# A change to a kernel

A Trainium2 kernel in raw Bass. Each change is traced through the code before it is run; then its result is given, and at the end why.

## The inputs

From the reference program:

~~~python
kernel_name = 'mk_flamingo_gated_d1_seqx_r4_4fb9d1'
~~~

The reference program's inputs, by name, type and shape:

~~~text
x: float32 [4, 1024, 256]
ctx_1024: float32 [4, 154, 256]
mask_BxS2_bk0: bool [4, 154]
g_xattn: float32 [1]
g_ffn: float32 [1]
L0_xattn_W_Q: float32 [256, 256]
L0_xattn_b_Q: float32 [256]
L0_xattn_W_K: float32 [256, 256]
L0_xattn_b_K: float32 [256]
L0_xattn_W_V: float32 [256, 256]
L0_xattn_b_V: float32 [256]
L0_xattn_W_O: float32 [256, 256]
L0_xattn_b_O: float32 [256]
L0_ffn_w_gate: int32 [768, 256]
L0_ffn_w_up: int32 [768, 256]
L0_ffn_w_down: int32 [256, 768]
~~~

## The kernel

This version passes the check below. Parts that the changes do not touch are left out, as marked.

~~~python
from contextlib import ExitStack
import concourse.bass as bass
from concourse import mybir
ALU = mybir.AluOpType
ACT = mybir.ActivationFunctionType
AX = mybir.AxisListType
F32 = mybir.dt.float32
F16 = mybir.dt.float16
I32 = mybir.dt.int32
U8 = mybir.dt.uint8
P = 128
EPS = 1e-5
WEIGHT_SCALE = 1.0 / 127.0
BATCH, SEQ, DIM = 4, 1024, 256
# ... lines 15 to 17 left out
HIDDEN = 768
CHUNK = 512
TILES = CHUNK // P
CHUNKS = BATCH * SEQ // CHUNK
PER_BATCH = SEQ // CHUNK
DT = DIM // P
HT = HIDDEN // P
# ... lines 25 to 39 left out
EXP_SCALE = 1.0 / (QK_SCALE * QK_SCALE * DH ** 0.5)
NARROW_MAX = 127.0
X_SCALE = 1024.0
# ... lines 43 to 46 left out
def flamingo_block(nc, x, ctx_t, mask, g_xattn, g_ffn, w_q, b_q, w_k, b_k, w_v, b_v, w_o, b_o,
# ... lines 48 to 50 left out
    with ExitStack() as ctx:
        def sb(name, shape, dtype=F32, stack=ctx):
            return stack.enter_context(nc.sbuf_tensor(name, shape, dtype))
        def sem(name, stack=ctx):
            return stack.enter_context(nc.semaphore(name))
        x_sb = sb("x_sb", [P, CHUNKS * TILES, DIM])
        ident = sb("ident", [P, P])
        ffn_gate = sb("ffn_gate", [P, 1])
        wi_gu = sb("wi_gu", [P, DT, 2, HIDDEN], I32)
        wi_d = sb("wi_d", [P, HT, DIM], I32)
        stats = sb("stats", [P, TILES, 6])
        mean_var = sb("mean_var", [P, TILES, 2])
        var_eps = sb("var_eps", [P, TILES])
        minus_half = sb("minus_half", [P, TILES])
        eps = sb("eps", [P, TILES])
# ... lines 66 to 71 stand in the diff
        narrow_flag = sb("narrow_flag", [1, 1], I32)
# ... lines 73 to 85 stand in the diff
                             mean_var, var_eps, eps, minus_half, rstd, xh, xh_t)
def first(n):
    return isinstance(n, int) and n == 0
def inverse_deviation(pool, n, stats_done, pool_step, var_eps, mean_var, eps, minus_half, rstd):
    pool.wait_ge(stats_done, n + 1)
    pool.tensor_tensor(var_eps[:], mean_var[:, :, 1], eps[:], ALU.add).then_inc(pool_step, 1)
    pool.wait_ge(pool_step, 2 * n + 1)
    pool.tensor_tensor(rstd[:], var_eps[:], minus_half[:], ALU.pow).then_inc(pool_step, 1)
def row_stats(dve, n, x_sb, stats, mean_var, stats_step, stats_done, normed, waiter):
    if not first(n):
        dve.wait_ge(normed, n)
    for t in range(TILES):
        last = dve.bn_stats(stats[:, t, :], x_sb[:, (TILES * n + t) % (TILES * CHUNKS), :])
    last.then_inc(stats_step, 1)
    dve.wait_ge(stats_step, n + 1)
    dve.tensor_copy(waiter[:], stats[:, 0, 0:1])
    for t in range(TILES):
        last = dve.bn_aggr(mean_var[:, t, :], stats[:, t, :])
    last.then_inc(stats_done, 1)
def normalise_rows(dve, n, x_sb, xh, mean_var, rstd, pool_step, xt_psum, normed):
    dve.wait_ge(pool_step, 2 * n + 2)
    if not first(n):
        dve.wait_ge(xt_psum, DT * n)
    for t in range(TILES):
        last = dve.tensor_scalar(xh[:, t, :], x_sb[:, TILES * n + t, :], mean_var[:, t, 0:1],
# ... lines 111 to 117 stand in the diff
    def a_sem(name):
        return sem(name, st)
    wq = a_sb("wq", [P, DT, DIM])
# ... lines 121 to 130 left out
    ctx2 = a_sb("ctx2", [P, DT, BATCH, 2, KEYS])
    mask_u8 = a_sb("mask_u8", [P, BATCH, KEYS], U8)
# ... lines 133 to 153 left out
    w_wide = a_sb("w_wide", [P, 2])
    ones_col = a_sb("ones_col", [P, 1])
    w_count = a_sb("w_count", [1, 1])
# ... lines 157 to 164 left out
    mx_bank = [bank(f"mx_bank{i}") for i in range(3)]
    st_bank = [bank(f"st_bank{i}") for i in range(2)]
# ... lines 167 to 204 left out
    xt_psum = a_sem("xt_psum")
    xt_sb = a_sem("xt_sb")
# ... lines 207 to 215 left out
    mxt_sb = a_sem("mxt_sb")
    max_stacked = a_sem("max_stacked")
    w_converted = a_sem("w_converted")
# ... lines 219 to 224 stand in the diff
    pv_psum = a_sem("pv_psum")
    pv_sb = a_sem("pv_sb")
    nt_psum = a_sem("nt_psum")
    rec_done = a_sem("rec_done")
    att_done = a_sem("att_done")
    at_psum = a_sem("at_psum")
# ... lines 231 to 240 stand in the diff
    def all_chunks(engine, chunk):
        with engine.Fori(0, BATCH - 1) as b:
            for j in range(PER_BATCH):
                chunk(b * PER_BATCH + j, b, j)
        for j in range(PER_BATCH):
            chunk((BATCH - 1) * PER_BATCH + j, BATCH - 1, j)
# ... lines 247 to 250 left out
    def peeled(b):
        return isinstance(b, int)
    with nc.Block() as block:
        @block.sync
        def _(sp):
# ... lines 256 to 259 left out
            sp.dma_start(wk[:], rows(w_k)).then_inc(k_params, 16)
            for t in range(DT):
                sp.dma_start(ctx2[:, t, :, 0, :], keys_t[:, t]).then_inc(k_params, 16)
            sp.dma_start(bk[:], b_k).then_inc(k_params, 16)
            sp.dma_start(wq[:], rows(w_q)).then_inc(q_params, 16)
            sp.dma_start(bq[:], b_q).then_inc(q_params, 16)
            sp.dma_start(x_sb[:, TILES:2 * TILES, :], x_rows[:, TILES:2 * TILES, :]).then_inc(x_second, 16)
            def bounce_q(n, parity, i, t):
                part, done, bounced = ((q_hi, q_hi_done, q_hi_bounced), (q_lo, q_lo_done, q_lo_bounced))[i]
                sp.wait_ge(done, DT * n + t + 1)
                sp.dma_start(q_scratch[parity, i, P * t:P * t + P, :], part[:, t, :]).then_inc(bounced[t], 16)
            def stack_half(n, parity, t):
                for block_row, i, bounced in ((0, 0, q_hi_bounced), (32, 0, q_hi_bounced), (64, 1, q_lo_bounced)):
                    sp.wait_ge(bounced[t], 16 * n + 16)
                    sp.dma_start(q_stack[block_row:block_row + 32, parity, HALF_PAIRS * t:HALF_PAIRS * (t + 1), :],
                                 q_scratch[parity, i, P * t:P * t + P, :].rearrange("(a d) n -> d a n", d=32)
                                 ).then_inc(q_stacked[t], 16)
            def stack_q(n, parity):
                bounce_q(n, parity, 0, 0)
                bounce_q(n, parity, 1, 0)
                bounce_q(n, parity, 0, 1)
                stack_half(n, parity, 0)
                bounce_q(n, parity, 1, 1)
                stack_half(n, parity, 1)
# ... lines 284 to 308 left out
            sp.dma_start(wv[:], rows(w_v)).then_inc(v_params, 16)
# ... lines 310 to 315 left out
            stack_half(0, 0, 0)
            bounce_q(0, 0, 0, 1)
            bounce_q(0, 0, 1, 1)
            for block_row, i in ((0, 0), (32, 1), (64, 0)):
                stack_k(1, block_row, i)
            stack_half(0, 0, 1)
            sp.dma_start(wo[:], rows(w_o)).then_inc(o_params, 16)
            sp.dma_start(bv[:], b_v).then_inc(o_params, 16)
            for g, gate in enumerate((g_xattn, g_ffn)):
                sp.dma_start(gates[:, g:g + 1], wide(gate).broadcast_to([P, 1])).then_inc(gate_params, 16)
            sp.dma_start(bo[:], wide(b_o).broadcast_to([P, DIM])).then_inc(gate_params, 16)
            sp.dma_start(x_sb[:, 2 * TILES:3 * TILES, :], x_rows[:, 2 * TILES:3 * TILES, :]).then_inc(x_third, 16)
            sp.wait_ge(v_step, 4)
            sp.wait_ge(v_fixed, 4)
            sp.wait_ge(zeroed, 2)
# ... lines 331 to 338 stand in the diff
            sp.dma_start(wi_d[:], rows(w_down_t)).then_inc(weights_loaded, 16)
            def chunk(c, b, j):
                moves_v = j == PER_BATCH - 1 and not peeled(b)
# ... lines 342 to 344 left out
                if not (peeled(b) and j == PER_BATCH - 1):
# ... lines 346 to 348 left out
                if not peeled(b):
                    stack_q(c + 2, j)
            all_chunks(sp, chunk)
        @block.gpsimd
        def _(pool):
            pool.dma_start(mask_u8[:], mask.unsqueeze(0).broadcast_to([P, BATCH, KEYS])).then_inc(mask_loaded, 16)
            pool.memset(ident[:], 0.0).then_inc(pool_init, 1)
            pool.memset(minus_half[:], -0.5).then_inc(pool_init, 1)
            pool.memset(eps[:], EPS).then_inc(pool_init, 1)
# ... lines 358 to 369 left out
            for r in range(2):
                pool.dma_start(k_stack[MAX_ROW + r:MAX_ROW + r + 1, :, :, :, r * KEYS:r * KEYS + KEYS]
                               .rearrange("q t b a k -> q (t b a) k"),
                               unit_row[0:1, :].unsqueeze(1).broadcast_to([1, BATCH * PAIRS, KEYS])).then_inc(fixed_rows, 16)
            pool.dma_start(q_stack[MASK_ROW:MASK_ROW + 1, :, :, :].rearrange("q s a n -> q (s a) n"),
                           mask_ones[0:1, :].unsqueeze(1).broadcast_to([1, 2 * PAIRS, CHUNK])).then_inc(fixed_rows, 16)
# ... lines 376 to 386 left out
            def normalise_x(n):
                pool.wait_ge({1: x_second, 2: x_third}.get(n, x_rest) if isinstance(n, int) else x_rest, 16)
                pool.wait_ge(pool_step, 2 * n + 2)
                pool.wait_ge(xt_psum, DT * n)
                rows_n = x_sb[:, bass.ds(TILES * (0 if isinstance(n, int) and n == CHUNKS else n), TILES), :]
                pool.tensor_tensor(xh[:], rows_n,
                                   mean_var[:, :, 0:1].broadcast_to([P, TILES, DIM]), ALU.subtract).then_inc(centred, 1)
                pool.wait_ge(centred, n)
                pool.tensor_tensor(xh[:], xh[:], rstd[:].unsqueeze(2).broadcast_to([P, TILES, DIM]),
                                   ALU.mult).then_inc(normed, 1)
# ... lines 397 to 427 left out
            pool.wait_ge(weights_loaded, 48)
            pool.tensor_copy(w_gu16[:], wi_gu[:]).then_inc(w_converted, 1)
            pool.tensor_copy(w_d16[:], wi_d[:]).then_inc(w_converted, 1)
            with pool.Fori(0, CHUNKS - 3) as c:
                prepare(c + 3)
            inverse_deviation(pool, CHUNKS, stats_done, pool_step, var_eps, mean_var, eps, minus_half, rstd)
            normalise_x(CHUNKS)
        @block.scalar
        def _(act):
            act.sem_inc(exp_done, CREDIT["exp_done"])
            act.sem_inc(pv_sb, CREDIT["pv_sb"])
# ... lines 439 to 441 left out
            act.wait_ge(params_ready, 2)
            def xt_copy(n, t):
# ... lines 444 to 450 stand in the diff
                    act.wait_ge(q_hi_bounced[t], 16 * n)
                act.activation(q_hi[:, t, :], work[t][:, :], ACT.Identity, bias=bq[:, t:t + 1]).then_inc(q_hi_done, 1)
            def exp_tile(c, i):
# ... lines 454 to 457 left out
                act.activation(probs[0:n, i % (2 * ST_PER_GROUP), :], st_bank[i % 2][0:n, :], ACT.Exp,
                               scale=EXP_SCALE).then_inc(exp_done, 1)
            def pv_copy(c, g):
                act.wait_ge(pv_psum, GROUPS * c + (g + 1 + CREDIT["pv_psum"]))
                act.wait_ge(nt_psum, GROUPS * c + (g - 1 + CREDIT["nt_psum"]))
                act.copy(ou[:, g % 2, :], pv_bank[:, :]).then_inc(pv_sb, 1)
            def at_copy(c, t):
                act.wait_ge(at_psum, DT * c + (t + 1 + CREDIT["at_psum"]))
                act.wait_ge(o_psum, 2 * c + CREDIT["o_psum"])
                act.copy(att_t[:, t, :], (work[1], mx_bank[2])[t][:, :]).then_inc(at_sb, 1)
            def prepare_q(n):
                for t in range(DT):
                    xt_copy(n, t)
                for t in range(DT):
                    q_copy(n, t)
            def v_copies(b):
                for part, (tile, r) in enumerate(PV_PARTS):
# ... lines 475 to 477 left out
                    act.activation(v_all[0:m, b, :, part, 0, :], heads, ACT.Copy,
                                   scale=head_rows[0:m, r:r + 1] if tile == 1 else 1.0).then_inc(v_step, 1)
            def mask_rows_of(t):
                act.wait_ge(mask_step, 4)
                act.wait_ge(k_zeroed, 1)
                for b in range(BATCH):
                    last = act.copy(k_stack[MASK_ROW:MASK_ROW + 1, t, b, :, :].rearrange("q a (r k) -> q (a r) k", r=2),
# ... lines 485 to 487 left out
            prepare_q(0)
            mask_rows_of(1)
            act.wait_ge(pool_init, 7)
# ... lines 491 to 501 stand in the diff
            act.activation(att_gate[:], gates[:, 0:1], ACT.Tanh).then_inc(gates_tanh, 1)
            act.activation(ffn_gate[:], gates[:, 1:2], ACT.Tanh).then_inc(gates_tanh, 1)
            for t in range(DT):
                last = act.copy(bv_wide[:, t, :], bv[:, t:t + 1].broadcast_to([P, P]))
            last.then_inc(bv_ready, 1)
            act.wait_ge(gates_tanh, 2)
            act.activation(wo[:], wo[:], ACT.Copy, scale=att_gate[:, 0:1]).then_inc(wo_ready, 1)
# ... lines 509 to 511 left out
            def chunk(c, b, j):
# ... lines 513 to 517 left out
                last_chunk = peeled(b) and j == PER_BATCH - 1
                if not peeled(b):
                    for t in range(DT):
# ... lines 521 to 526 stand in the diff
                    exp_tile(c + 1, 0)
                    exp_tile(c + 1, 1)
                if not peeled(b):
                    q_copy(c + 2, 1)
                if not last_chunk:
# ... lines 532 to 537 stand in the diff
            all_chunks(act, chunk)
        @block.vector
        def _(dve):
            dve.sem_inc(mx_reduced, CREDIT["mx_reduced"])
            dve.sem_inc(x1_done, CREDIT["x1_done"])
            def chunk_stats(n):
                row_stats(dve, n, x_sb, stats, mean_var, stats_step, stats_done, normed, waiter)
            def chunk_norm(n):
                normalise_rows(dve, n, x_sb, xh, mean_var, rstd, pool_step, xt_psum, normed)
            dve.wait_ge(x_first, 16)
            chunk_stats(0)
# ... lines 549 to 551 left out
            dve.tensor_reduce(some_valid[:], mask_f[:], AX.X, ALU.min).then_inc(mask_step, 1)
            dve.wait_ge(mask_step, 2)
            dve.tensor_scalar(some_valid[:], some_valid[:], -QK_SCALE, QK_SCALE, ALU.mult, ALU.add).then_inc(mask_step, 1)
# ... lines 555 to 560 left out
            def split_k(t):
# ... lines 562 to 572 left out
                dve.tensor_tensor(k_lo[:, t], k_f[:, t], k_hi[:, t], ALU.subtract).then_inc(k_split, 1)
            def q_low(n, t):
# ... lines 575 to 577 left out
                dve.scalar_tensor_tensor(q_lo[:, t, :], work[t][:, :], bq[:, t:t + 1], q_hi[:, t, :],
                                         ALU.add, ALU.subtract).then_inc(q_lo_done, 1)
# ... lines 580 to 584 left out
            def max_tile(n, m):
# ... lines 586 to 588 left out
                dve.wait_ge(mx_psum, MX * n + m + 1)
                dve.tensor_reduce(neg_max[:, t, 2 * p:2 * p + 2],
                                  mx_bank[m % 3][:, 0:PAIR_KEYS].rearrange("q (r k) -> q r k", r=2),
                                  AX.X, ALU.max, negate=True).then_inc(mx_reduced, 1)
            def max_copy(n):
# ... lines 594 to 596 left out
                dve.tensor_scalar(neg_max_t[:, :], mx_bank[0][0:HEADS, :], 1.0 / MAX_UNIT, None,
                                  ALU.mult).then_inc(mxt_sb, 1)
            def normalise(c, g):
# ... lines 600 to 605 left out
                dve.tensor_tensor(dst, src[:, :, :, 0, :], rec[:, g % 2].unsqueeze(3).broadcast_to([P, TILES, 4, DH]),
                                  ALU.mult).then_inc(att_done, 1)
# ... lines 608 to 613 left out
            for m in range(MX):
                max_tile(0, m)
                if m in Q1_LOW_AT:
                    q_low(1, Q1_LOW_AT.index(m))
# ... lines 618 to 620 left out
            dve.scalar_tensor_tensor(bo[:], bo[:], att_gate[:, 0:1], pv_bank[:, 0:DIM], ALU.mult,
                                     ALU.add).then_inc(bo_ready, 1)
            dve.wait_ge(x_third, 16)
            chunk_stats(2)
            def chunk(c, b, j):
                last_chunk = peeled(b) and j == PER_BATCH - 1
                if last_chunk:
                    dve.wait_ge(weights_loaded, 48)
                    dve.tensor_reduce(w_top[:, 0:1], wi_gu[:].rearrange("p t w n -> p (t w n)"), AX.X,
                                      ALU.max, apply_absolute_value=True)
                    dve.tensor_reduce(w_top[:, 1:2], wi_d[:].rearrange("p t n -> p (t n)"), AX.X,
# ... lines 632 to 641 stand in the diff
                            max_tile(c + 1, m)
                    if g >= 2:
                        normalise(c, g - 2)
                if not last_chunk:
                    max_copy(c + 1)
                normalise(c, 2)
                if not peeled(b):
                    dve.wait_ge(x_rest, 16)
# ... lines 650 to 656 stand in the diff
        @block.tensor
        def _(pe):
            pe.sem_inc(pv_psum, CREDIT["pv_psum"])
            pe.sem_inc(nt_psum, CREDIT["nt_psum"])
            pe.sem_inc(at_psum, CREDIT["at_psum"])
            pe.sem_inc(o_psum, CREDIT["o_psum"])
            def x_transposes(n, t):
# ... lines 664 to 670 stand in the diff
                for k in range(DT):
                    last = pe.matmul(work[t][:, :], wq[:, k, P * t:P * t + P], xh_t[:, k, :],
                                     start=(k == 0), stop=(k == DT - 1))
                last.then_inc(q_psum, 1)
            def max_scores(n, b, parity, m):
                t, p = max_place(m)
                if m % (MX // DT) == 0:
                    pe.wait_ge(q_stacked[m // (MX // DT)], 16 * STACK_DMAS * (n + 1))
                    if m == 0 and not first(n):
                        pe.wait_ge(mxt_sb, n)
                before = m - 3 if m >= 3 else (MX - 2, MX - 1, MX - 3)[m] - MX
                pe.wait_ge(mx_reduced, MX * n + (before + 1 + CREDIT["mx_reduced"]))
                pe.matmul(mx_bank[m % 3][:, 0:PAIR_KEYS], q_stack[0:MAX_ROW, parity, p, P * t:P * t + P],
                          k_stack[0:MAX_ROW, p // HALF_PAIRS, b, p % HALF_PAIRS, :], start=True, stop=True).then_inc(mx_psum, 1)
            def max_transposes(n):
                pe.wait_ge(mx_reduced, MX * n + (MX + CREDIT["mx_reduced"]))
# ... lines 687 to 689 left out
            def scores(c, b, parity, i):
                if i == 0:
                    pe.wait_ge(max_stacked, 16 * 2 * (c + 1))
                tile, p = i % 3, i // 3
                m = TILE_ROWS[tile]
                pe.wait_ge(exp_done, ST_PER_CHUNK * c + (i - 1 + CREDIT["exp_done"]))
                pe.matmul(st_bank[i % 2][0:m, :], k_stack[:, p // HALF_PAIRS, b, p % HALF_PAIRS, ROWS * tile:ROWS * tile + m],
                          q_stack[:, parity, p, :], start=True, stop=True).then_inc(st_psum, 1)
# ... lines 698 to 713 left out
            def norm_transposes(c, g):
                pe.wait_ge(pv_sb, GROUPS * c + (g + 1 + CREDIT["pv_sb"]))
                for i in range(TILES):
                    last = pe.transpose(nt_bank[g][:, P * i:P * i + P], ou[:, g % 2, P * i:P * i + P], ident[:])
                last.then_inc(nt_psum, 1)
            def att_transposes(c, t):
                pe.wait_ge(att_done, GROUPS * c + 2 * t + 2)
                for i in range(TILES):
                    last = pe.transpose((work[1], mx_bank[2])[t][:, P * i:P * i + P], att[:, i, P * t:P * t + P], ident[:])
                last.then_inc(at_psum, 1)
            def out_project(c, u, k):
                if k:
                    pe.wait_ge(at_sb, DT * c + DT)
                for i in range(2):
                    q0 = P * (2 * u + i)
                    last = pe.matmul(work[u][:, DIM * i:DIM * i + DIM], att_t[:, k, q0:q0 + P], wo[:, k, :],
# ... lines 730 to 737 stand in the diff
                    keys = ctx2[:, :, b, :, :].rearrange("p t r k -> p t (r k)")
                    for k in range(DT):
                        last = pe.matmul(v_banks[tile][0:m, 0:DIM], keys[:, k, ROWS * tile:ROWS * tile + m], wv[:, k, :],
                                         start=(k == 0), stop=(k == DT - 1))
                    last.then_inc(v_psum, 1)
            def k_project(t):
                for half in range(2):
                    if t:
                        pe.wait_ge(k_step, half + 1)
                    for k in range(DT):
                        last = pe.matmul(st_bank[half][:, 0:PAIR_KEYS], wk[:, k, P * t:P * t + P],
                                         ctx2[:, k, 2 * half:2 * half + 2, 0, :], start=(k == 0), stop=(k == DT - 1))
                    last.then_inc(k_psum, 1)
            def first_maxes(m0, m1):
                for m in range(m0, m1):
                    if m % (MX // DT) == 0:
                        pe.wait_ge(k_stacked[m // (MX // DT)], 16 * K_STACK_DMAS)
                        pe.wait_ge(mask_rows, m // (MX // DT) + 1)
                    max_scores(0, 0, 0, m)
# ... lines 757 to 759 left out
            for t in range(DT):
                x_transposes(0, t)
# ... lines 762 to 767 left out
            v_project(0)
            v_project(1)
            pe.wait_ge(fixed_rows, 16 * FIXED_ROW_DMAS)
            first_maxes(0, 9)
# ... lines 772 to 787 stand in the diff
            for k in range(DT):
                last = pe.matmul(pv_bank[:, 0:DIM], bv_wide[:, k, :], wo[:, k, :], start=(k == 0), stop=(k == DT - 1))
            last.then_inc(bo_psum, 1)
            max_transposes(0)
            for i in range(ST_PER_GROUP):
                scores(0, 0, 0, i)
            pe.wait_ge(mxt_sb, 1)
            pe.wait_ge(bo_ready, 1)
            pe.wait_ge(zeroed, 3)
            def chunk(c, b, j):
# ... lines 798 to 807 stand in the diff
                    def maxes(count):
                        for _ in range(count):
                            if order and not last_chunk:
                                max_scores(n, nb, nj, order.pop(0))
                    for s in range(2):
                        scores(c, b, j, i + 2 * s)
                        maxes(1)
                        scores(c, b, j, i + 2 * s + 1)
# ... lines 816 to 818 left out
                    scores(c, b, j, i + 4)
                    maxes(1)
                    scores(c, b, j, i + 5)
# ... lines 822 to 825 left out
                    maxes(MX)
                values(c, b, GROUPS - 1, 0)
                if not last_chunk:
# ... lines 829 to 831 left out
                if not peeled(b):
                    for t in range(DT):
                        x_transposes(c + 2, t)
                att_transposes(c, 0)
                values(c, b, GROUPS - 1, 1)
# ... lines 837 to 850 stand in the diff
                    pe.wait_ge(q_lo_done, DT * (c + 2) + 1)
# ... lines 852 to 862 stand in the diff
                    scores(n, nb, nj, 5)
                out_project(c, 1, 1)
            all_chunks(pe, chunk)
def feed_forward(nc, st, sb, sem, out_rows, x_sb, ident, ffn_gate, wi_gu, wi_d, stats, mean_var,
                 var_eps, eps, minus_half, rstd, xh, xh_t):
    def f_sb(name, shape, dtype=F32):
        return sb(name, shape, dtype, st)
    def f_sem(name):
        return sem(name, st)
    w_gu = f_sb("w_gu", [P, DT, 2, HIDDEN])
    w_d = f_sb("w_d", [P, HT, DIM])
    waiter = f_sb("f_waiter", [P, 1])
    silu = f_sb("silu", [P, 2, CHUNK])
    hidden = f_sb("hidden", [P, 2, HT, CHUNK])
# ... lines 877 to 879 left out
    xt_bank = [bank(f"xt_bank{i}") for i in range(2)]
# ... lines 881 to 888 left out
    xt_psum = f_sem("f_xt_psum")
    xt_sb = f_sem("f_xt_sb")
# ... lines 891 to 904 left out
    with nc.Block() as block:
        @block.sync
        def _(sp):
# ... lines 908 to 912 left out
            sp.wait_ge(stored, 16 * CHUNKS)
        @block.gpsimd
        def _(pool):
            pool.sem_inc(pool_step, 2)
            with pool.Fori(0, CHUNKS - 1) as c:
                inverse_deviation(pool, c + 1, stats_done, pool_step, var_eps, mean_var, eps, minus_half, rstd)
# ... lines 919 to 928 stand in the diff
                    act.wait_ge(gate_psum, HT * c + h + 1)
                    if not (first(c) and h < 2):
                        act.wait_ge(hidden_done, HT * c + h - 1)
# ... lines 932 to 934 left out
        def _(dve):
            dve.sem_inc(y_done, Y_CREDIT)
            for done in (stats_step, stats_done, normed):
                dve.sem_inc(done, 1)
            dve.tensor_scalar(w_d[:], wi_d[:], WEIGHT_SCALE, None, ALU.mult).then_inc(w_ready, 1)
            def chunk_stats(n):
                row_stats(dve, n, x_sb, stats, mean_var, stats_step, stats_done, normed, waiter)
            def chunk_norm(n):
                normalise_rows(dve, n, x_sb, xh, mean_var, rstd, pool_step, xt_psum, normed)
            def residual(c, u):
                dve.wait_ge(down_psum, 2 * c + u + 1)
                rows = x_sb[:, bass.ds(TILES * c + 2 * u, 2), :]
                dve.scalar_tensor_tensor(rows, down_bank[u][:, :].rearrange("q (t d) -> q t d", t=2),
                                         ffn_gate[:, 0:1], rows, ALU.mult, ALU.add).then_inc(y_done, 1)
            def chunk(c, parity):
                last_chunk = isinstance(c, int) and c == CHUNKS - 1
# ... lines 951 to 953 left out
                for h in range(HT):
                    dve.wait_ge(up_psum, HT * c + h + 1)
                    dve.wait_ge(silu_done, HT * c + h + 1)
                    dve.tensor_tensor(hidden[:, parity, h, :], up_bank[h % 2][:, :], silu[:, h % 2, :],
                                      ALU.mult).then_inc(hidden_done, 1)
# ... lines 959 to 966 left out
        def _(pe):
            pe.wait_ge(w_ready, 2)
            def x_transposes(n):
                if not first(n):
                    pe.wait_ge(normed, n + 1)
                for t in range(DT):
                    if not first(n):
                        pe.wait_ge(xt_sb, DT * n)
                    for i in range(TILES):
                        last = pe.transpose(xt_bank[t][:, P * i:P * i + P], xh[:, i, P * t:P * t + P], ident[:])
                    last.then_inc(xt_psum, 1)
            def gate_up(c, h):
                if not (first(c) and h < 2):
                    pe.wait_ge(hidden_done, HT * c + h - 1)
                for which, (banks, done) in enumerate(((gate_bank, gate_psum), (up_bank, up_psum))):
                    for k in range(DT):
                        last = pe.matmul(banks[h % 2][:, :], w_gu[:, k, which, P * h:P * h + P], xh_t[:, k, :],
                                         start=(k == 0), stop=(k == DT - 1))
                    last.then_inc(done, 1)
            def down(c, parity, u):
                pe.wait_ge(hidden_done, HT * c + HT)
                pe.wait_ge(y_done, 2 * c + (u - 1 + Y_CREDIT))
                for i in range(2):
                    q0 = P * (2 * u + i)
                    for h in range(HT):
# ... lines 992 to 998 stand in the diff
                    gate_up(c, h)
                    if h == 1 and not first(c):
                        for u in range(2):
                            down(c - 1, 1 - parity, u)
                if isinstance(c, int) and c == CHUNKS - 1:
                    for u in range(2):
                        down(c, parity, u)
                else:
# ... lines 1007 to 1020 stand in the diff
    h_lo = f_sb("h_lo", [P, 2, HT, CHUNK], F16)
    out_gate = f_sb("out_gate", [P, 1])
    def bank(name):
        return st.enter_context(nc.psum_tensor("n_" + name, [P, 512], F32))
    xt_bank = [bank(f"xt_bank{i}") for i in range(2)]
# ... lines 1026 to 1033 left out
    xt_psum = f_sem("xt_psum")
    xt_hi_done = f_sem("xt_hi_done")
    xt_lo_done = f_sem("xt_lo_done")
# ... lines 1037 to 1041 left out
    h_lo_done = f_sem("h_lo_done")
# ... lines 1043 to 1046 left out
    def loop(engine, chunk):
# ... lines 1048 to 1051 left out
        chunk(CHUNKS - 1, (CHUNKS - 1) % 2)
    with nc.Block() as block:
        @block.sync
        def _(sp):
# ... lines 1056 to 1060 left out
            sp.wait_ge(stored, 16 * CHUNKS)
        @block.gpsimd
        def _(pool):
            pool.sem_inc(pool_step, 2)
            with pool.Fori(0, CHUNKS - 1) as c:
# ... lines 1066 to 1071 stand in the diff
                    act.wait_ge(xt_psum, DT * n + t + 1)
                    if not (isinstance(n, int) and n < 2) and t == 0:
                        act.wait_ge(up_psum, HT * (n - 1))
                    act.activation(xt_hi[:, parity, t, :], xt_bank[t][:, :], ACT.Copy, scale=X_SCALE).then_inc(xt_hi_done, 1)
            def high(c, parity, h):
                act.wait_ge(hidden_done, HT * c + h + 1)
# ... lines 1078 to 1084 stand in the diff
                    if not (first(c) and h < 2):
                        act.wait_ge(hidden_done, HT * c + h - 1)
                    act.activation(silu[:, h % 2, :], gate_bank[h % 2][:, :], ACT.Silu,
                                   scale=WEIGHT_SCALE / X_SCALE).then_inc(silu_done, 1)
                    if h >= 1:
                        high(c, parity, h - 1)
                    if h == 2 and not (isinstance(c, int) and c == CHUNKS - 1):
                        x_high(c + 1, 1 - parity)
                high(c, parity, HT - 1)
            loop(act, chunk)
        @block.vector
        def _(dve):
# ... lines 1097 to 1102 stand in the diff
                normalise_rows(dve, n, x_sb, xh, mean_var, rstd, pool_step, xt_psum, normed)
            def x_low(n, parity):
                for t in range(DT):
                    dve.wait_ge(xt_hi_done, DT * n + t + 1)
                    dve.scalar_tensor_tensor(xt_lo[:, parity, t, :], xt_bank[t][:, :], X_SCALE, xt_hi[:, parity, t, :],
                                             ALU.mult, ALU.subtract).then_inc(xt_lo_done, 1)
            def low(c, parity, h):
                dve.wait_ge(h_hi_done, HT * c + h + 1)
                dve.tensor_tensor(h_lo[:, parity, h, :], hidden[:, h % 2, :], h_hi[:, parity, h, :],
                                  ALU.subtract).then_inc(h_lo_done, 1)
            def residual(c, u):
                dve.wait_ge(down_psum, 2 * c + u + 1)
# ... lines 1115 to 1122 stand in the diff
                    dve.wait_ge(up_psum, HT * c + h + 1)
                    dve.wait_ge(silu_done, HT * c + h + 1)
                    if not (first(c) and h < 2):
                        dve.wait_ge(h_lo_done, HT * c + h - 1)
# ... lines 1127 to 1133 stand in the diff
                    if h == 1 and not last_chunk:
                        chunk_norm(c + 1)
                    if h in (3, 4) and not first(c):
                        residual(c - 1, h - 3)
                    if h == 2 and not last_chunk:
                        x_low(c + 1, 1 - parity)
                low(c, parity, HT - 1)
                if last_chunk:
# ... lines 1142 to 1145 left out
        def _(pe):
            def x_transposes(n):
                if not first(n):
                    pe.wait_ge(normed, n + 1)
                for t in range(DT):
                    if not first(n):
                        pe.wait_ge(xt_lo_done, DT * n)
                    for i in range(TILES):
                        last = pe.transpose(xt_bank[t][:, P * i:P * i + P], xh[:, i, P * t:P * t + P], ident[:])
                    last.then_inc(xt_psum, 1)
            def gate_up(c, parity, h):
                if not (first(c) and h < 2):
                    pe.wait_ge(hidden_done, HT * c + h - 1)
                for which, (banks, done) in enumerate(((gate_bank, gate_psum), (up_bank, up_psum))):
                    for part in (xt_hi, xt_lo):
                        for k in range(DT):
                            last = pe.matmul(banks[h % 2][:, :], w_gu[:, k, which, P * h:P * h + P], part[:, parity, k, :],
# ... lines 1163 to 1179 stand in the diff
                pe.wait_ge(xt_lo_done, DT * c + DT)
                for h in range(HT):
                    gate_up(c, parity, h)
                    if h == 2 and not last_chunk:
                        x_transposes(c + 1)
                    if h in (1, 2) and not first(c):
                        down(c - 1, 1 - parity, h - 1)
                if last_chunk:
# ... lines 1188 to 1221 left out
~~~

## The check

Each version is built for the chip and then run in the instruction-level simulator with its race detector on. The run must end, and the outputs must be finite and agree with the reference within bounds. A version can fail by a data race, a semaphore race, a deadlock, NaN or inf, wrong values, a read of memory that it has not written, or a refusal by the build. The simulator fills memory that was never written with NaN and refuses most reads of bytes that still belong to an earlier tile.

## Change 1, to the kernel above

~~~diff
--- before.py
+++ after.py
@@ -66,6 +66,8 @@
         rstd = sb("rstd", [P, TILES])
         xh = sb("xh", [P, TILES, DIM])
         xh_t = sb("xh_t", [P, DT, CHUNK])
+        xt_hi = sb("xt_hi", [P, 2, DT, CHUNK], F16)
+        xt_lo = sb("xt_lo", [P, 2, DT, CHUNK], F16)
         weights_loaded = sem("weights_loaded")
         w_gu16 = sb("w_gu16", [P, DT, 2, HIDDEN], F16)
         w_d16 = sb("w_d16", [P, HT, DIM], F16)
@@ -73,13 +75,13 @@
         with ExitStack() as att_stack:
             attention(nc, att_stack, sb, sem, x_rows, x_sb, ident, ffn_gate, wi_gu, wi_d, stats,
                       mean_var, var_eps, eps, minus_half, rstd, xh, xh_t, weights_loaded,
-                      w_gu16, w_d16, narrow_flag, ctx_t, mask, g_xattn, g_ffn, w_q, b_q, w_k, b_k, w_v, b_v, w_o, b_o,
+                      w_gu16, w_d16, narrow_flag, xt_hi, xt_lo, ctx_t, mask, g_xattn, g_ffn, w_q, b_q, w_k, b_k, w_v, b_v, w_o, b_o,
                       w_gate_t, w_up_t, w_down_t)
         narrow = nc.values_load(narrow_flag[0:1, 0:1], min_val=0, max_val=1)
         with nc.If(narrow != 0):
             with ExitStack() as ffn_stack:
                 feed_forward_narrow(nc, ffn_stack, sb, sem, out_rows, x_sb, ident, ffn_gate, w_gu16, w_d16,
-                                    stats, mean_var, var_eps, eps, minus_half, rstd, xh)
+                                    stats, mean_var, var_eps, eps, minus_half, rstd, xh, xt_hi, xt_lo)
         with nc.Else():
             with ExitStack() as ffn_stack:
                 feed_forward(nc, ffn_stack, sb, sem, out_rows, x_sb, ident, ffn_gate, wi_gu, wi_d, stats,
@@ -111,7 +113,8 @@
                                  rstd[:, t:t + 1], ALU.subtract, ALU.mult)
     last.then_inc(normed, 1)
 def attention(nc, st, sb, sem, x_rows, x_sb, ident, ffn_gate, wi_gu, wi_d, stats, mean_var, var_eps,
-              eps, minus_half, rstd, xh, xh_t, weights_loaded, w_gu16, w_d16, narrow_flag, ctx_t, mask, g_xattn, g_ffn,
+              eps, minus_half, rstd, xh, xh_t, weights_loaded, w_gu16, w_d16, narrow_flag,
+              xt_hi, xt_lo, ctx_t, mask, g_xattn, g_ffn,
               w_q, b_q, w_k, b_k, w_v, b_v, w_o, b_o, w_gate_t, w_up_t, w_down_t):
     def a_sb(name, shape, dtype=F32):
         return sb(name, shape, dtype, st)
@@ -219,6 +222,9 @@
     wide_found = a_sem("wide_found")
     wide_counted = a_sem("wide_counted")
     narrow_set = a_sem("narrow_set")
+    next_sb = a_sem("next_sb")
+    next_hi_done = a_sem("next_hi_done")
+    next_lo_done = a_sem("next_lo_done")
     st_psum = a_sem("st_psum")
     exp_done = a_sem("exp_done")
     v_ready = [a_sem(f"v_ready{g}") for g in range(GROUPS)]
@@ -231,10 +237,12 @@
     at_sb = a_sem("at_sb")
     o_psum = a_sem("o_psum")
     x1_done = a_sem("x1_done")
+    xt_bank = mx_bank[1:]
+    next_bank = st_bank
     nt_bank = [work[0], work[1], work[0], mx_bank[1]]
     v_banks = [st_bank[0], st_bank[1], pv_bank]
     MX = TILES * PAIRS
-    Q1_LOW_AT = (25, 29)
+    Q1_LOW_AT = (14, 18)
     MX_STEPS = [0, 10, 21, MX]
     CREDIT = {"mx_reduced": 3, "exp_done": 2, "pv_psum": 2, "pv_sb": 2, "nt_psum": 2, "at_psum": DT,
               "o_psum": 2, "x1_done": 2}
@@ -331,8 +339,13 @@
             for g in range(GROUPS):
                 sp.dma_start(v_cur[0:ROWS, 2 * g:2 * g + 2, :, :, :],
                              v_all[0:ROWS, 0, 2 * g:2 * g + 2, :, :, :]).then_inc(v_ready[g], 16)
-            stack_q(1, 1)
+            bounce_q(1, 1, 0, 0)
+            bounce_q(1, 1, 1, 0)
+            bounce_q(1, 1, 0, 1)
+            stack_half(1, 1, 0)
+            bounce_q(1, 1, 1, 1)
             stack_max(0, 0)
+            stack_half(1, 1, 1)
             sp.dma_start(x_sb[:, 3 * TILES:, :], x_rows[:, 3 * TILES:, :]).then_inc(x_rest, 16)
             sp.dma_start(wi_gu[:, :, 0, :], rows(w_gate_t)).then_inc(weights_loaded, 16)
             sp.dma_start(wi_gu[:, :, 1, :], rows(w_up_t)).then_inc(weights_loaded, 16)
@@ -444,7 +457,7 @@
                 act.wait_ge(xt_psum, DT * n + t + 1)
                 if not first(n):
                     act.wait_ge(q_psum, DT * n)
-                act.copy(xh_t[:, t, :], mx_bank[1 + t][:, :]).then_inc(xt_sb, 1)
+                act.copy(xh_t[:, t, :], xt_bank[t][:, :]).then_inc(xt_sb, 1)
             def q_copy(n, t):
                 act.wait_ge(q_psum, DT * n + t + 1)
                 if not first(n):
@@ -491,11 +504,8 @@
             act.wait_ge(v_fixed, 1)
             v_copies(0)
             v_copies(1)
-            for t in range(DT):
-                xt_copy(1, t)
+            prepare_q(1)
             v_copies(2)
-            for t in range(DT):
-                q_copy(1, t)
             v_copies(3)
             act.wait_ge(gate_params, 48)
             act.wait_ge(o_params, 32)
@@ -521,6 +531,10 @@
                         xt_copy(c + 2, t)
                 at_copy(c, 0)
                 pv_copy(c, GROUPS - 1)
+                if last_chunk:
+                    for t in range(DT):
+                        act.wait_ge(xt_psum, DT * CHUNKS + t + 1)
+                        act.activation(xt_hi[:, 0, t, :], next_bank[t][:, :], ACT.Copy, scale=X_SCALE).then_inc(next_hi_done, 1)
                 if not peeled(b):
                     q_copy(c + 2, 0)
                 if not last_chunk:
@@ -532,6 +546,9 @@
                     exp_tile(c + 1, 2)
                     exp_tile(c + 1, 3)
                 at_copy(c, 1)
+                if last_chunk:
+                    for t in range(DT):
+                        act.copy(xh_t[:, t, :], next_bank[t][:, :]).then_inc(next_sb, 1)
                 if not last_chunk:
                     exp_tile(c + 1, 4)
                     exp_tile(c + 1, 5)
@@ -632,10 +649,6 @@
                                       ALU.max, apply_absolute_value=True).then_inc(wide_found, 1)
                     dve.wait_ge(wide_found, 1)
                     dve.tensor_scalar(w_wide[:], w_top[:], NARROW_MAX, None, ALU.is_gt).then_inc(wide_found, 1)
-                    dve.wait_ge(wide_counted, 1)
-                    dve.tensor_reduce(w_count[:], mx_bank[0][0:1, 0:2], AX.X, ALU.max).then_inc(narrow_set, 1)
-                    dve.wait_ge(narrow_set, 1)
-                    dve.tensor_scalar(narrow_flag[:], w_count[:], 0.0, None, ALU.is_equal).then_inc(narrow_set, 1)
                 for g in range(1, GROUPS):
                     if not last_chunk:
                         for m in range(MX_STEPS[g - 1], MX_STEPS[g]):
@@ -650,7 +663,17 @@
                     chunk_stats(c + 3)
                     for t in range(DT):
                         q_low(c + 2, t)
+                if last_chunk:
+                    dve.wait_ge(wide_counted, 1)
+                    dve.tensor_reduce(w_count[:], mx_bank[0][0:1, 0:2], AX.X, ALU.max).then_inc(narrow_set, 1)
+                    dve.wait_ge(narrow_set, 1)
+                    dve.tensor_scalar(narrow_flag[:], w_count[:], 0.0, None, ALU.is_equal).then_inc(narrow_set, 1)
                 normalise(c, 3)
+                if last_chunk:
+                    for t in range(DT):
+                        dve.wait_ge(next_hi_done, t + 1)
+                        dve.scalar_tensor_tensor(xt_lo[:, 0, t, :], next_bank[t][:, :], X_SCALE, xt_hi[:, 0, t, :],
+                                                 ALU.mult, ALU.subtract).then_inc(next_lo_done, 1)
                 for u in range(2):
                     residual(c, u)
             all_chunks(dve, chunk)
@@ -664,7 +687,7 @@
                 if t == 0:
                     pe.wait_ge(normed, n + 1)
                 for i in range(TILES):
-                    last = pe.transpose(mx_bank[1 + t][:, P * i:P * i + P], xh[:, i, P * t:P * t + P], ident[:])
+                    last = pe.transpose((next_bank if isinstance(n, int) and n == CHUNKS else xt_bank)[t][:, P * i:P * i + P], xh[:, i, P * t:P * t + P], ident[:])
                 last.then_inc(xt_psum, 1)
             def q_project(n, t):
                 pe.wait_ge(xt_sb, DT * n + DT)
@@ -730,8 +753,8 @@
                                      start=(k == 0 and i == 0), stop=bool(k), skip_group_check=True)
                 if k:
                     last.then_inc(o_psum, 1)
-            def v_project(b):
-                for tile in range(3):
+            def v_project(b, tiles=range(3)):
+                for tile in tiles:
                     m = TILE_ROWS[tile]
                     if b:
                         pe.wait_ge(v_step, 4 * (b - 1) + (1, 3, 4)[tile])
@@ -772,16 +795,18 @@
             pe.wait_ge(mx_reduced, 9 + CREDIT["mx_reduced"])
             for t in range(DT):
                 x_transposes(1, t)
-            v_project(2)
             pe.wait_ge(xt_sb, 2 * DT)
             pe.wait_ge(q_lo_done, DT)
-            first_maxes(9, 16)
+            first_maxes(9, 12)
             q_project(1, 0)
-            first_maxes(16, 22)
+            first_maxes(12, 16)
             q_project(1, 1)
-            first_maxes(22, 27)
-            v_project(3)
-            first_maxes(27, MX)
+            first_maxes(16, 19)
+            for b in range(2, BATCH):
+                for tile in range(3):
+                    v_project(b, [tile])
+                    first_maxes(19 + 2 * (3 * (b - 2) + tile), 21 + 2 * (3 * (b - 2) + tile))
+            first_maxes(31, MX)
             pe.wait_ge(v_step, 4 * BATCH)
             pe.wait_ge(bv_ready, 1)
             pe.wait_ge(wo_ready, 1)
@@ -798,10 +823,6 @@
                 n, nb, nj = c + 1, (b if j == 0 else b + 1), 1 - j
                 last_chunk = peeled(b) and j == PER_BATCH - 1
                 for g in range(1, GROUPS):
-                    if last_chunk and g == 2:
-                        pe.wait_ge(wide_found, 2)
-                        pe.matmul(mx_bank[0][0:1, 0:2], ones_col[:], w_wide[:], start=True,
-                                  stop=True).then_inc(wide_counted, 1)
                     i = ST_PER_GROUP * g
                     m0, m1 = MX_STEPS[g - 1], MX_STEPS[g]
                     order = list(range(m0, m1))
@@ -837,14 +858,20 @@
                 if not peeled(b):
                     pe.wait_ge(att_done, GROUPS * c + 3)
                     q_project(c + 2, 0)
-                if not last_chunk:
+                if not peeled(b):
                     scores(n, nb, nj, 0)
                     scores(n, nb, nj, 1)
                 pe.wait_ge(at_sb, DT * c + 1)
                 if not peeled(b):
                     q_project(c + 2, 1)
+                if last_chunk:
+                    pe.wait_ge(wide_found, 2)
+                    pe.matmul(mx_bank[0][0:1, 0:2], ones_col[:], w_wide[:], start=True,
+                              stop=True).then_inc(wide_counted, 1)
+                    for t in range(DT):
+                        x_transposes(CHUNKS, t)
                 norm_transposes(c, 3)
-                if not last_chunk:
+                if not peeled(b):
                     scores(n, nb, nj, 2)
                     scores(n, nb, nj, 3)
                 if not peeled(b):
@@ -852,11 +879,17 @@
                 else:
                     pe.wait_ge(att_done, GROUPS * c + 3)
                 out_project(c, 0, 0)
+                if peeled(b) and not last_chunk:
+                    scores(n, nb, nj, 0)
+                    scores(n, nb, nj, 1)
                 att_transposes(c, 1)
                 if not peeled(b):
                     pe.wait_ge(q_lo_done, DT * (c + 2) + 2)
                 out_project(c, 1, 0)
                 if not last_chunk:
+                    if peeled(b):
+                        scores(n, nb, nj, 2)
+                        scores(n, nb, nj, 3)
                     scores(n, nb, nj, 4)
                 out_project(c, 0, 1)
                 if not last_chunk:
@@ -919,10 +952,13 @@
         @block.scalar
         def _(act):
             act.activation(w_gu[:], wi_gu[:], ACT.Copy, scale=WEIGHT_SCALE).then_inc(w_ready, 1)
+            act.sem_inc(xt_sb, DT)
             def chunk(c, parity):
                 for t in range(DT):
+                    if first(c):
+                        break
                     act.wait_ge(xt_psum, DT * c + t + 1)
-                    if not first(c) and t == 0:
+                    if t == 0:
                         act.wait_ge(up_psum, HT * c)
                     act.copy(xh_t[:, t, :], xt_bank[t][:, :]).then_inc(xt_sb, 1)
                 for h in range(HT):
@@ -992,7 +1028,7 @@
                         last = pe.matmul(down_bank[u][:, DIM * i:DIM * i + DIM], hidden[:, parity, h, q0:q0 + P],
                                          w_d[:, h, :], start=(h == 0), stop=(h == HT - 1))
                 last.then_inc(down_psum, 1)
-            x_transposes(0)
+            pe.sem_inc(xt_psum, DT)
             def chunk(c, parity):
                 pe.wait_ge(xt_sb, DT * c + DT)
                 for h in range(HT):
@@ -1007,14 +1043,12 @@
                     x_transposes(c + 1)
             loop(pe, chunk)
 def feed_forward_narrow(nc, st, sb, sem, out_rows, x_sb, ident, ffn_gate, w_gu, w_d, stats, mean_var,
-                        var_eps, eps, minus_half, rstd, xh):
+                        var_eps, eps, minus_half, rstd, xh, xt_hi, xt_lo):
     def f_sb(name, shape, dtype=F32):
         return sb("n_" + name, shape, dtype, st)
     def f_sem(name):
         return sem("n_" + name, st)
     waiter = f_sb("waiter", [P, 1])
-    xt_hi = f_sb("xt_hi", [P, 2, DT, CHUNK], F16)
-    xt_lo = f_sb("xt_lo", [P, 2, DT, CHUNK], F16)
     silu = f_sb("silu", [P, 2, CHUNK])
     hidden = f_sb("hidden", [P, 2, CHUNK])
     h_hi = f_sb("h_hi", [P, 2, HT, CHUNK], F16)
@@ -1066,6 +1100,7 @@
                 inverse_deviation(pool, c + 1, stats_done, pool_step, var_eps, mean_var, eps, minus_half, rstd)
         @block.scalar
         def _(act):
+            act.sem_inc(xt_hi_done, DT)
             act.mul(out_gate[:], ffn_gate[:], WEIGHT_SCALE / HIDDEN_SCALE).then_inc(gate_ready, 1)
             def x_high(n, parity):
                 for t in range(DT):
@@ -1078,7 +1113,6 @@
                 if h == 0 and not (isinstance(c, int) and c < 2):
                     act.wait_ge(down_psum, 2 * (c - 1))
                 act.copy(h_hi[:, parity, h, :], hidden[:, h % 2, :]).then_inc(h_hi_done, 1)
-            x_high(0, 0)
             def chunk(c, parity):
                 for h in range(HT):
                     act.wait_ge(gate_psum, HT * c + h + 1)
@@ -1097,6 +1131,7 @@
             dve.sem_inc(y_done, Y_CREDIT)
             for done in (stats_step, stats_done, normed):
                 dve.sem_inc(done, 1)
+            dve.sem_inc(xt_lo_done, DT)
             def chunk_stats(n):
                 row_stats(dve, n, x_sb, stats, mean_var, stats_step, stats_done, normed, waiter)
             def chunk_norm(n):
@@ -1115,8 +1150,8 @@
                 rows = x_sb[:, bass.ds(TILES * c + 2 * u, 2), :]
                 dve.scalar_tensor_tensor(rows, down_bank[u][:, :].rearrange("q (t d) -> q t d", t=2),
                                          out_gate[:, 0:1], rows, ALU.mult, ALU.add).then_inc(y_done, 1)
-            x_low(0, 0)
             dve.wait_ge(gate_ready, 1)
+            chunk_stats(1)
             def chunk(c, parity):
                 last_chunk = isinstance(c, int) and c == CHUNKS - 1
                 for h in range(HT):
@@ -1127,7 +1162,7 @@
                     dve.scalar_tensor_tensor(hidden[:, h % 2, :], up_bank[h % 2][:, :],
                                              HIDDEN_SCALE * WEIGHT_SCALE / X_SCALE, silu[:, h % 2, :],
                                              ALU.mult, ALU.mult).then_inc(hidden_done, 1)
-                    if h == 0 and not last_chunk:
+                    if h == 0 and not last_chunk and not first(c):
                         chunk_stats(c + 1)
                     if h >= 1:
                         low(c, parity, h - 1)
@@ -1163,17 +1198,18 @@
                                              start=(part is xt_hi and k == 0), stop=(part is xt_lo and k == DT - 1))
                     last.then_inc(done, 1)
             def down(c, parity, u):
-                pe.wait_ge(h_lo_done, HT * c + HT)
                 pe.wait_ge(y_done, 2 * c + (u - 1 + Y_CREDIT))
                 for i in range(2):
                     q0 = P * (2 * u + i)
                     for h in range(HT):
+                        if (u, i) == (0, 0) and h >= HT - 2:
+                            pe.wait_ge(h_lo_done, HT * c + h + 1)
                         for part in (h_hi, h_lo):
                             last = pe.matmul(down_bank[u][:, DIM * i:DIM * i + DIM], part[:, parity, h, q0:q0 + P],
                                              w_d[:, h, :], start=(h == 0 and part is h_hi),
                                              stop=(h == HT - 1 and part is h_lo))
                 last.then_inc(down_psum, 1)
-            x_transposes(0)
+            pe.sem_inc(xt_psum, DT)
             def chunk(c, parity):
                 last_chunk = isinstance(c, int) and c == CHUNKS - 1
                 pe.wait_ge(xt_hi_done, DT * c + DT)
~~~

### Trace

1. Hunks, in order.
 - Outer scope gains `xt_hi`, `xt_lo` [P, 2, DT, CHUNK] F16, passed to attention and to the narrow feed-forward.
 - New semaphores `next_sb`, `next_hi_done`, `next_lo_done`. `xt_bank = mx_bank[1:]`, `next_bank = st_bank`; `Q1_LOW_AT` becomes (14, 18).
 - SP: `stack_q(1, 1)` is unrolled, with `stack_max(0, 0)` before the last `stack_half`.
 - ACT: `prepare_q(1)` before `v_copies(2)`; in the last chunk, copies of `next_bank` to `xt_hi` and later to `xh_t`.
 - DVE: the `w_count`/`narrow_flag` pair moves behind `normalise(c, 2)`; `xt_lo` is formed after `normalise(c, 3)`.
 - PE: `x_transposes(CHUNKS, t)` into `st_bank`; start-up maxima and v projections interleaved; the wide count matmul moved; scores of the peeled chunk moved.
 - Wide feed-forward: chunk 0 transposes and copies removed, `xt_sb` and `xt_psum` preset by DT.
 - Narrow feed-forward: the same, with `xt_hi_done`, `xt_lo_done`, `xt_psum` preset; `chunk_stats(1)` early; `down` waits on `h_lo_done` only inside its loop.

2. Space: the two tensors are 2*2*512*2 = 4096 bytes each, 8 KiB together, now live in attention as well. The attention total cannot be formed from the printed lines.

3. Start-up order. MX = 4*8 = 32. Maxima run 9-12, 12-16, 16-19, then six pairs 19..31, then 31..32: each once, in order. Could DVE stop at `q_low(1, 0)` after max 14? It needs `q_project(1, 0)`, which PE issues after max 11. `q_low(1, 1)` after max 18 needs `q_project(1, 1)`, issued after max 15, and max 15 needs only reduction 12. PE's `v_project(2)` needs `v_step` from `v_copies(1)`, ahead of `prepare_q(1)` on ACT. No cycle.

4. SP: does `stack_max(0, 0)` need the second half of q stack 1? It serves chunk 0 maxima, whose reductions need only q stack 0. `bounce_q` calls keep their order. This closes.

5. Peeled chunk c = 6. PE now issues scores 0, 1 after `out_project(c, 0, 0)`, and 2, 3, 4 before `out_project(c, 0, 1)`, which waits for `at_sb`. ACT runs exp 0 to 3, then `at_copy(c, 1)`; `att_transposes(c, 1)` stands before scores 2, 3. Score 4 needs three exps done, all ahead of `at_copy(c, 1)` on ACT. It proceeds.

6. Last chunk, c = 7. PE waits `normed` ≥ 9. DVE made stats 8 at c = 5 (`chunk_stats(c + 3)`), on rows modulo 32, hence rows of chunk 0. Pool's `normalise_x(8)` waits `xt_psum` ≥ 16, reached by the transposes of chunk 7 in c = 5. So `normed` reaches 9 without anything later. ACT waits 17 and 18, which the two new transposes give. DVE's wait for `wide_counted` comes after `normalise(c, 2)`; PE's matmul needs `at_sb` for half 0 only, which rests on `normalise` 0 and 1. No deadlock. The wait inside `values` that would show `st_bank` drained is left out.

7. Who reads `st_bank[t]` then? ACT writes `xt_hi`, then DVE, behind `dve.wait_ge(next_hi_done, t + 1)`, reads the bank for `xt_lo`. ACT reads the same bank again with `act.copy(xh_t[:, t, :], next_bank[t][:, :])`. Is that ordered with DVE? `at_copy(c, 1)` waits for `at_psum`, whose transposes wait `att_done` = 4c+4, that is `normalise(c, 3)`, which stands before the `xt_lo` instructions. No printed wait takes `next_lo_done`. ACT and DVE may thus read one bank together; the Trainium skill's PSUM page counts read against read from two engines on one bank and quadrant as a collision. Whether the simulator reports two reads is uncertain, so this one is possible, not certain.

8. Wide feed-forward: `xt_sb` preset 2 meets PE's `DT * c + DT` at c = 0, and `xh_t` was written by ACT in the attention block. PE's `xt_psum` preset makes chunk 1's transposes reach 3 and 4. This closes.

9. Narrow presets. `chunk_stats(1)`: `normed` 1 is preset, `stats_step` goes 1 to 2, `stats_done` to 2, and Pool's `n + 1` = 2 is met. `chunk_norm(1)` waits `pool_step` 4 (2 + 2) and `xt_psum` 2. PE's `x_transposes(1)` waits `xt_lo_done` 2, preset. The stats of chunk 1 are made once, since h = 0 is skipped for `first(c)`. These close.

10. `down`: the old `pe.wait_ge(h_lo_done, HT * c + HT)` went; now only h = 4 and 5 wait (`h >= HT - 2`, HT = 6). What orders h = 0..3? In a middle chunk, `down(c - 1, .., 0)` follows `gate_up(c, 1)`, which waits `hidden_done` ≥ 6c+1-1 = 6c, so hidden (c-1, 5) is complete. Before that instruction DVE waits `h_lo_done` ≥ 6(c-1)+4, so low parts 0..3 and their high parts are complete. Middle trips are sound.

11. Last chunk, c = 7: the final `down(7)` must follow `gate_up(7, 5)`. That call waits `hidden_done` ≥ 42+5-1 = 46: hidden 0..3 of chunk 7. Hidden 3 waited `h_lo_done` ≥ 42+2, so only parts 0 and 1 are covered. `down` then waits `y_done` for 2*7-1 = 13 residuals, i.e. `residual(6, 0)`, which DVE issues at h = 3, behind `low(c, parity, 2)`. That covers part 2.

12. Is part 3 covered? `low(7, .., 3)` is issued at DVE's h = 4, after hidden 4 and after `residual(6, 0)`. `high(7, .., 3)` is issued on ACT after silu 4. PE has no wait on either: `gate_up(7, 5)` asks 46, and `y_done` asks 13, not 14. The first `h_lo_done` wait stands at h = 4, value 42+5, after the h = 3 matmuls with `h_hi` and `h_lo` are issued. So PE reads `h_hi[:, 1, 3]` and `h_lo[:, 1, 3]` with nothing ordering them after their writers. The body after the final `if last_chunk:` is left out, but the hunk does not touch it, and the old `down` carried its own wait. By time, PE reaches h = 3 after eight 512-column matmuls and six of 256 columns, roughly when silu 4, hidden 4 and low 3 finish; a margin of time is not an order.

13. Weighing. Counts, presets and start-up order hold. The read of part 3 in the last narrow `down` is unordered on every schedule if the narrow branch runs, as it does when no weight magnitude exceeds `NARROW_MAX` = 127. The double read of `st_bank` comes earlier but may not be reported. Both are of the same kind, so a data race is the forecast.

Verdict before the run: it fails with a data race (chance of passing: 12 in 100).

### Result

The version failed with a data race.

~~~text
PsumBankConflict: PSUM bank conflict (core 0): Activation READ(st_bank0) and the earlier DVE READ(st_bank0) both use PSUM bank 5, partitions 0-31, and nothing orders them: the earlier instruction is DVE instruction #469 and engine Activation is only synchronized with DVE instructions through #468.
Prior Instruction I-1799 : DVE TensorScalarPtr wait:S[next_hi_done]>=1 out=[dt.float16@xt_lo_set:[[2048, 128], [1, 512]]] in=[dt.float32@st_bank0_set:[[512, 128], [1, 512]], 1024, dt.float16@xt_hi_set:[[2048, 128], [1, 512]]] op0=AluOpType.mult reverse0=False op1=AluOpType.subtract reverse1=False apply_transpose=False is_tensor_scalar_addr=False is_scalar_tensor_tensor=True is_tensor_tensor_scan=False negate_second_output=False  update:S[next_lo_done]++1
Current Instruction I-986 : ACT TensorCopy out=[dt.float32@xh_t_set:[[1024, 128], [1, 512]]] in=[dt.float32@st_bank0_set:[[512, 128], [1, 512]]]  update:S[next_sb]++1
~~~

## Trying a fix

Step 7 found it: DVE #469 is the `xt_lo` read of `st_bank0`; Activation, synced through #468 (`normalise(c, 3)`), copies that bank to `xh_t`. ACT must await `next_lo_done`. Step 12's part 3 is the same slip: `down` must begin waiting one `h` earlier.

~~~diff
--- before.py
+++ after.py
@@ -549,4 +549,5 @@
                 if last_chunk:
                     for t in range(DT):
+                        act.wait_ge(next_lo_done, t + 1)
                         act.copy(xh_t[:, t, :], next_bank[t][:, :]).then_inc(next_sb, 1)
                 if not last_chunk:
@@ -1203,5 +1204,5 @@
                     q0 = P * (2 * u + i)
                     for h in range(HT):
-                        if (u, i) == (0, 0) and h >= HT - 2:
+                        if (u, i) == (0, 0) and h >= HT - 3:
                             pe.wait_ge(h_lo_done, HT * c + h + 1)
                         for part in (h_hi, h_lo):
~~~

Each copy now follows DVE's read of its bank. DVE needs only `next_hi_done` and `normalise(c, 3)`, both fed before ACT's new waits, so no cycle forms. In the last `down`, the wait for 42+4 covers part 3; DVE issues `low` 3 without needing that `down`. Space is unchanged. The feed-forward presets, not yet reached when the fault appeared, remain the main risk; a pass is likely. Chance of passing: 84 in 100.

The patched version passed the check.

The run confirms that the two waits on `next_lo_done` close the reported pair and the like pair on `st_bank[1]` without deadlock; nothing ran on a chip. Each orders the copy of one bank, so these waits cure the fault. The earlier wait in `down` was not tested alone: the pass does not prove that its absence would have been reported, though the counts call for it.

## Why change 1 failed

The deciding rule is on the Trainium skill's PSUM page: two engines on one bank and quadrant collide, reads against reads included, so each pair needs an order. Before the change the narrow branch's ACT read each bank once per chunk, ahead of DVE, and the wide branch's ACT copied from its own banks. Where the two reads overlap, a chip raises `PSUM_COLLISION` and colliding readers mostly get wrong data.

The trace in hindsight. Step 7 found the exact pair, but the verdict leaned on steps 11 and 12. Step 7 is too weak in "so this one is possible, not certain": the pair is unordered on every schedule. Step 13 repeats the doubt with "may not be reported"; it was reported.

The counts in steps 11 and 12 recompute: 46, 44, 13, and 47 for the first `h_lo_done` wait. The gap at part 3 is likely real, but it rests on left-out lines after the final `if last_chunk:`, and no run reported it. The patched version waits from h = 3 on, which covers it. Step 2's total stays unformed.

To carry over. When a change adds an engine's access to a PSUM bank, list every access that other engines make to the same quadrants of that bank and find the wait that orders each pair. Two reads of one bank and quadrant from different engines need ordering as much as a read and a write.
